# A change to a kernel

A Trainium2 kernel in raw Bass. Each change is traced through the code before it is run; then its result is given, and at the end why.

## The inputs

From the reference program:

~~~python
kernel_name = 'mk_xattn_ffn_d1_seqx_r8_9e84fe'
~~~

The reference program's inputs, by name, type and shape:

~~~text
x: float32 [4, 256, 256]
ctx_1024: float32 [4, 256, 128]
L0_xattn_Wq: float32 [256, 2048]
L0_xattn_Wk: float32 [128, 2048]
L0_xattn_Wv: float32 [128, 2048]
L0_xattn_Wo: float32 [2048, 256]
L0_xattn_gq: float32 [128]
L0_xattn_gk: float32 [128]
L0_ffn_W_fc: float32 [1024, 256]
L0_ffn_W_proj: float32 [256, 1024]
~~~

## The kernel

This version passes the check below. Parts that the changes do not touch are left out, as marked.

~~~python
import concourse.bass as bass
from concourse import mybir
from contextlib import ExitStack
def xattn_ffn(nc, x, ctx, Wq, Wk, Wv, Wo, gq, gk, W_fc, W_proj, out):
    f32 = mybir.dt.float32
    f32r = mybir.dt.float32r
    bf16 = mybir.dt.bfloat16
    ALU = mybir.AluOpType
    ACT = mybir.ActivationFunctionType
    AX = mybir.AxisListType
    P = 128
    B, SQ, DIM = x.shape
    SKV, CD = ctx.shape[1:]
    D = gq.shape[0]
    H = Wq.shape[1] // D
    HID = W_fc.shape[0]
    GROUP = 64
    NT = B * SQ // P
    KC = DIM // P
    HT = HID // P
    HALF = B * SQ // 2
    QT = SQ // P
    KT = SKV // P
    T4 = HALF // P
    PAIRS = H // 2
    STEPS = B * PAIRS
    UT = 2 * KT
    NG = 2 * KC * HID // GROUP
    SG = NG // STEPS
    EPS = 1e-5
    EPS_F = 2.0 ** -23
    CLIP = 1.00117176771164e-08
# ... lines 33 to 35 left out
    flat3 = "p a b -> p (a b)"
    es = ExitStack()
    with es:
        def sb(name, shape, dt=f32):
            return es.enter_context(nc.sbuf_tensor(name, shape, dt))
        def sem(name):
            return es.enter_context(nc.semaphore(name))
# ... lines 43 to 54 left out
        ones = sb("ones", [P, 1])
# ... lines 56 to 67 left out
        WvT = sb("WvT", [P, H, CD])
# ... lines 69 to 85 left out
        ksq = sb("ksq", [P, UT, D])
# ... lines 87 to 89 left out
        kn = sb("kn", [P, UT, D])
# ... lines 91 to 95 left out
        qv = sb("qv", [P, UT])
        fq = sb("fq", [P, UT])
        mx = [sb(f"mx{u}", [P, QT]) for u in range(2)]
        nb = [sb(f"nb{u}", [P, QT]) for u in range(2)]
        su = [sb(f"su{u}", [P, QT]) for u in range(2)]
        rs = [sb(f"rs{u}", [P, QT]) for u in range(2)]
        Pr = [sb(f"Pr{u}", [P, QT, SKV]) for u in range(2)]
        PTh = [sb(f"PTh{u}", [P, KT, SQ], f32r) for u in range(2)]
        PTl = [sb(f"PTl{u}", [P, KT, SQ], f32r) for u in range(2)]
        Oh = [sb(f"Oh{u}", [P, SQ], f32r) for u in range(2)]
        Ol = [sb(f"Ol{u}", [P, SQ], f32r) for u in range(2)]
        hr = [Pr[0][:, :, :].rearrange(flat3), Pr[1][:, :, :].rearrange(flat3)]
        hs = [kn[:, :, :].rearrange(flat3), ksq[:, :, :].rearrange(flat3)]
        h4 = [qsq[:, :, :].rearrange(flat3), Wor[:, H // 2:H // 2 + 2, :].rearrange(flat3)]
        ha = ct[:, :, :].rearrange(flat3).rearrange("p (g t) -> p g t", g=2)
        fv = sb("fv", [P, NT])
        fr = sb("fr", [P, NT])
        yo = xn
        def bank(name):
            return es.enter_context(nc.psum_tensor(name, [P, 512], f32))
        bA = bank("bA")
        bB = bank("bB")
        bS = [bank("bS0"), bank("bS1")]
        bT = [bank("bT0"), bank("bT1")]
        bO = bank("bO")
        bY = bank("bY")
# ... lines 122 to 143 left out
        exp_done = [sem("exp_done0"), sem("exp_done1")]
        red_done = sem("red_done"); kv_done = sem("kv_done"); kn_done = sem("kn_done"); ql_done = sem("ql_done")
        ptl_done = [sem("ptl_done0"), sem("ptl_done1")]
# ... lines 147 to 149 left out
        rec_done = [sem("rec_done0"), sem("rec_done1")]
        pn_done = [sem("pn_done0"), sem("pn_done1")]
        rk_done = sem("rk_done"); fq_done = sem("fq_done"); x1_done = sem("x1_done")
        f1_done = sem("f1_done"); hr_done = sem("hr_done"); hs_done = sem("hs_done")
        sh_done = sem("sh_done"); sl_done = sem("sl_done"); h4_done = sem("h4_done"); ha_done = sem("ha_done")
        f2_done = sem("f2_done"); fs_done = sem("fs_done"); fv_done = sem("fv_done"); fr_done = sem("fr_done")
        yo_done = sem("yo_done")
        WWsteps = H // 2
        TURNS_C = NT * CD // 512
        turn_banks = [bS[0], bS[1], bT[0], bY, bS[0], bS[1]]
        wv_banks = [bS[0], bS[1], bT[0], bO]
        ww_banks = [bT[0], bO, bT[1], bY]
        wt_banks = [bS[0], bS[1], bT[0], bT[1]]
        x2_banks = [bO, bY, bT[0], bT[1]]
        sTh = WWh[:, :, :].rearrange(flat3).rearrange("p (j t) -> p j t", j=HT)
        sTl = WWl[:, :, :].rearrange(flat3).rearrange("p (j t) -> p j t", j=HT)
        h_banks = [bA, bB, bS[0]]
        f_banks = [[bS[1], bO], [bY, bT[0]]]
        fs_bank = bT[1]
        def known(n):
            return isinstance(n, int)
        block = es.enter_context(nc.Block())
        @block.sync
        def _(sp):
            def load_k(n, pair):
                if not known(n) or n >= 1:
                    sp.wait_ge(wk_done, n)
                sp.dma_start(Wkr[:, :, :].rearrange(flat3), Wk[:, bass.ds(2 * D * pair, 2 * D)]).then_inc(s_wk, 16)
            def load_q(n, pair):
                if not known(n) or n >= 1:
                    sp.wait_ge(wq_done, n)
                sp.dma_start(Wqr[:, :, :, :].rearrange("p c u d -> p c (u d)"),
                             Wq.rearrange("(c p) n -> p c n", p=P)[:, :, bass.ds(2 * D * pair, 2 * D)]).then_inc(s_wq, 16)
            sp.dma_start(xt[:, 0:QT, :], x_v[:, 0:QT, :]).then_inc(s_x[0], 16)
            sp.dma_start(ct[:, :, :], ctx_v).then_inc(s_c, 16)
            load_k(0, 0)
            load_q(0, 0)
            sp.dma_start(xt[:, QT:NT, :], x_v[:, QT:NT, :]).then_inc(s_x[1], 16)
            sp.dma_start(Wvr[:, :, :], Wv.rearrange("p (h d) -> p h d", d=D)).then_inc(s_wv, 16)
            for m in range(2):
                hs_ = slice(m * H // 2, (m + 1) * H // 2)
                sp.dma_start(Wor[:, hs_, :], Wo.rearrange("(h p) n -> p h n", p=P)[:, hs_, :]).then_inc(s_wo[m], 16)
                if m == 0:
                    load_k(1, 1)
                    load_q(1, 1)
            sp.dma_start(fpr[:, 0:NG // 2, :].rearrange(flat3).rearrange("p (j d) -> p j d", j=HT),
                         W_fc.rearrange("(j p) d -> p j d", p=P)).then_inc(s_ffn, 16)
            sp.dma_start(fpr[:, NG // 2:NG, :].rearrange(flat3).rearrange("p (t h) -> p t h", t=KC),
                         W_proj.rearrange("(t p) h -> p t h", p=P)).then_inc(s_ffn, 16)
            for b in range(B):
                f = b * PAIRS
                with sp.Fori(f + (0 if b else 2), f + PAIRS) as n:
                    load_k(n, n - f)
                    load_q(n, n - f)
            for n in range(4):
                sp.wait_ge(yo_done, n + 1)
                sp.dma_start(out_v[:, 2 * n:2 * n + 2, :], yo[:, 2 * n:2 * n + 2, :]).then_inc(s_out, 16)
            sp.wait_ge(s_out, 64)
        @block.gpsimd
        def _(gp):
            gp.memset(mhalf[:, :], -0.5).then_inc(s_mh, 1)
            gp.memset(ones[:, :], 1.0).then_inc(s_const, 1)
            gp.memset(ident[:, :], 0.0).then_inc(s_const0, 1)
            gp.memset(identb[:, :], 0.0).then_inc(s_const0, 1)
# ... lines 214 to 217 left out
            gp.wait_ge(s_mh, 1)
            def split(n, src, loaded, hi, lo, used, hi_done, done):
                if not known(n) or n >= 1:
                    gp.wait_ge(used, n)
                gp.wait_ge(loaded, 16 * (n + 1))
                gp.sem_inc(s_own, 1)
                gp.tensor_scalar(hi, src, 1.0, 1.0, ALU.mult, ALU.mult).then_inc(hi_done, 1)
                gp.wait_ge(hi_done, n + 1)
                gp.sem_inc(s_own, 1)
                gp.tensor_tensor(lo, src, hi.bitcast(f32), ALU.subtract).then_inc(done, 1)
            def split_q(n):
                flat = "p c u d -> p (c u d)"
                split(n, Wqr[:, :, :, :].rearrange(flat), s_wq, Wqh[:, :, :, :].rearrange(flat),
                      Wql[:, :, :, :].rearrange(flat), q_done, wqh_done, wq_done)
            def split_k(n):
                split(n, Wkr[:, :, :].rearrange(flat3), s_wk, Wkh[:, :, :].rearrange(flat3),
                      Wkl[:, :, :].rearrange(flat3), k_done, wkh_done, wk_done)
            def rsqrt_k(n):
                gp.wait_ge(kv_done, n + 1)
                gp.tensor_tensor(rk[:, :], kv[:, :], mhalf[:, 0:UT], ALU.pow).then_inc(rk_done, 1)
            def rsqrt_q(n):
                gp.wait_ge(qv_done, n + 1)
                gp.tensor_tensor(fq[:, :], qv[:, :], mhalf[:, 0:UT], ALU.pow).then_inc(fq_done, 1)
            def rsqrt_ln(call, b, rows=1):
                s = slice(b * QT, (b + rows) * QT)
                gp.wait_ge(s_lnv, call)
                gp.tensor_tensor(rstd[:, s], lnv[:, s], mhalf[:, 0:QT * rows], ALU.pow).then_inc(s_rstd, 1)
            def norm_p(n):
                gp.wait_ge(rec_done[0], n + 1)
                gp.sem_inc(s_own, 1)
                for t in range(QT):
                    last = gp.tensor_scalar(Pr[0][:, t, :], Pr[0][:, t, :], rs[0][:, t:t + 1], 1.0,
                                            ALU.mult, ALU.mult)
                last.then_inc(pn_done[0], 1)
            def ternary(i):
                gp.wait_ge(t_pn, i + 1)
                gp.tensor_tensor(wpos[:, :, :], wpos[:, :, :], wneg[:, :, :], ALU.subtract).then_inc(t_dif, 1)
                gp.wait_ge(t_dif, i + 1)
                gp.sem_inc(s_own, 1)
                gp.tensor_tensor(wt[:, bass.ds(SG * i, SG), :], wpos[:, :, :],
                                 gsr[:, :].unsqueeze(2).broadcast_to([P, SG, GROUP]), ALU.mult).then_inc(t_done, 1)
            rsqrt_ln(1, 0)
            split_k(0)
# ... lines 261 to 268 left out
            split_k(2)
            def body(i, ln=None):
                if not known(i) or i + 3 < STEPS:
                    split_k(i + 3)
                if not known(i) or i + 1 < STEPS:
                    rsqrt_q(i + 1)
                if not known(i) or i + 2 < STEPS:
                    split_q(i + 2)
                    rsqrt_k(i + 2)
                if not known(i) or i + 1 < STEPS:
                    norm_p(i + 1)
                ternary(i)
                if ln is not None:
                    rsqrt_ln(ln + 3, ln)
            for b in range(B):
                f = b * PAIRS
                body(f, ln=b - 1 if b else None)
                with gp.Fori(f + 1, f + PAIRS if b < B - 1 else STEPS - 3) as i:
                    body(i)
            for i in range(STEPS - 3, STEPS):
                body(i)
            rsqrt_ln(B + 2, B - 1)
            for g in range(2):
                for j in range(HT):
                    m = g * HT + j
                    gp.wait_ge(h4_done, m + 1)
                    if j == 0:
                        gp.tensor_copy(ha[:, g, :], h4[m % 2]).then_inc(ha_done, 1)
                    else:
                        gp.wait_ge(ha_done, m)
                        gp.tensor_tensor(ha[:, g, :], ha[:, g, :], h4[m % 2], ALU.add).then_inc(ha_done, 1)
                gp.wait_ge(fv_done, g + 1)
                gp.tensor_tensor(fr[:, g * T4:(g + 1) * T4], fv[:, g * T4:(g + 1) * T4], mhalf[:, 0:T4],
                                 ALU.pow).then_inc(fr_done, 1)
        @block.scalar
        def _(act):
            act.dma_start(gqt[:, :], gq.rearrange("(p o) -> p o", o=1)).then_inc(s_g, 16)
            act.dma_start(gkt[:, :], gk.rearrange("(p o) -> p o", o=1)).then_inc(s_g, 16)
            def turned(n):
                act.wait_ge(s_turn, n + 1)
                if n < TURNS_C:
                    dst = cTh[:, 4 * n:4 * n + 4, :]
                else:
                    dst = xTh[:, n - TURNS_C, :, :]
                act.activation(dst.rearrange(flat3), turn_banks[n][:, :], ACT.Copy).then_inc(s_th, 1)
            def k_square(n):
                act.wait_ge(k_done, n + 1)
                act.activation(ksq[:, :, :].rearrange(flat3), bB[:, :], ACT.Square).then_inc(ksq_done, 1)
            def q_parts(n):
                act.wait_ge(q_done, n + 1)
                act.activation(qsq[:, :, :].rearrange(flat3), bA[:, :], ACT.Square).then_inc(qsq_done, 1)
                act.activation(qh[:, :, :].rearrange(flat3), bA[:, :], ACT.Copy).then_inc(qh_done, 1)
            def pt_hi(i, u):
                act.wait_ge(pt_done[u], i + 1)
                act.activation(PTh[u][:, :, :].rearrange(flat3), bT[u][:, :], ACT.Copy).then_inc(pth_done[u], 1)
            def k_hi(n):
                act.wait_ge(kt_done, n + 1)
                act.activation(kh[:, :, :].rearrange(flat3), bT[1][:, :], ACT.Copy, scale=gg[:, 0:1]).then_inc(kh_done, 1)
            def o_hi(i, u):
                act.wait_ge(av_done, 2 * i + u + 1)
                act.activation(Oh[u][:, :], bO[:, u * SQ:(u + 1) * SQ], ACT.Copy).then_inc(oh_done, 1)
            def exps(n, u):
                act.wait_ge(nb_done[u], n + 1)
                for t in range(QT):
                    last = act.activation(Pr[u][:, t, :], bS[u][:, t * SKV:(t + 1) * SKV], ACT.Exp,
                                          bias=nb[u][:, t:t + 1], scale=fq[:, QT * u + t:QT * u + t + 1],
                                          accum_out=su[u][:, t:t + 1])
                last.then_inc(exp_done[u], 1)
            def norm_p(i):
                act.wait_ge(rec_done[1], i + 1)
                for t in range(QT):
                    last = act.activation(Pr[1][:, t, :], Pr[1][:, t, :], ACT.Copy, scale=rs[1][:, t:t + 1])
                last.then_inc(pn_done[1], 1)
            def ternary(i):
                act.wait_ge(s_ffn, 32)
                act.activation(wb[:, bass.ds(SG * i, SG), :].rearrange(flat3),
                               fpr[:, bass.ds(SG * i, SG), :].rearrange(flat3), ACT.Copy, scale=2.0).then_inc(t_wb, 1)
                act.wait_ge(t_wb, i + 1)
                for k in range(SG):
                    last = act.activation(wabs[:, k, :], wb[:, bass.ds(SG * i + k, 1), :].rearrange(flat3), ACT.Abs,
                                          accum_out=gsum[:, bass.ds(SG * i + k, 1)])
                last.then_inc(t_sum, 1)
            def wv_copy(n):
                act.wait_ge(s_wvT, n + 1)
                act.activation(WvT[:, 4 * n:4 * n + 4, :].rearrange(flat3), wv_banks[n][:, :], ACT.Copy).then_inc(s_wvc, 1)
            def ww_hi(n):
                act.wait_ge(s_ww, n + 1)
                act.activation(WWh[:, 2 * n:2 * n + 2, :].rearrange(flat3), ww_banks[n % 4][:, :],
                               ACT.Copy).then_inc(s_wwh, 1)
            act.wait_ge(s_c, 16)
            act.activation(ch[:, :, :], ct[:, :, :], ACT.Copy).then_inc(s_ch, 1)
            for n in range(TURNS_C + 1):
                turned(n)
# ... lines 362 to 379 left out
            ww_hi(7)
            def body(i):
                ahead = not known(i) or i + 1 < STEPS
                if ahead:
                    q_parts(i + 1)
                    k_hi(i + 1)
                pt_hi(i, 0)
                if not known(i) or i + 2 < STEPS:
                    k_square(i + 2)
                norm_p(i)
                ternary(i)
                o_hi(i, 0)
                pt_hi(i, 1)
                if ahead:
                    exps(i + 1, 0)
                o_hi(i, 1)
                if ahead:
                    exps(i + 1, 1)
            with act.Fori(0, STEPS - 2) as i:
                body(i)
            body(STEPS - 2)
            body(STEPS - 1)
            def weights(n):
                act.wait_ge(s_wt, n + 1)
                act.activation((w1T[:, n, :] if n < 2 else w2T[:, 4 * (n - 2):4 * (n - 2) + 4, :].rearrange(flat3)),
                               wt_banks[n][:, :].bitcast(bf16), ACT.Copy).then_inc(s_wtc[0], 1)
            def turned_2(b):
                act.wait_ge(s_turn, TURNS_C + B + b + 1)
                act.activation(xTh[:, b, :, :].rearrange(flat3), x2_banks[b][:, :], ACT.Copy).then_inc(s_th, 1)
            weights(0)
            turned_2(0)
            turned_2(1)
            weights(2)
            for m in range(2 * HT):
                if m == 2:
                    turned_2(2)
                    turned_2(3)
                act.wait_ge(f1_done, m + 1)
                act.activation(hr[m % 2], h_banks[m % 3][:, :], ACT.Relu).then_inc(hr_done, 1)
                act.wait_ge(hr_done, m + 1)
                if m >= 2:
                    act.wait_ge(sl_done, m - 1)
                act.activation(hs[m % 2], hr[m % 2], ACT.Square).then_inc(hs_done, 1)
                act.wait_ge(hs_done, m + 1)
                if m >= 2:
                    act.wait_ge(ha_done, m - 1)
                act.activation(h4[m % 2], hs[m % 2], ACT.Square).then_inc(h4_done, 1)
        @block.tensor
        def _(pe):
            def three(dst, sth, stl, mvh, mvl, start, stop, **kw):
                pe.matmul(dst, sth, mvh, start=start, stop=False, **kw)
                pe.matmul(dst, sth, mvl, start=False, stop=False, **kw)
                return pe.matmul(dst, stl, mvh, start=False, stop=stop, **kw)
            def turn_x(dst, b):
                for c in range(KC):
                    for t in range(QT):
                        last = pe.transpose(dst[:, (QT * c + t) * P:(QT * c + t + 1) * P],
                                            xn[:, QT * b + t, c * P:(c + 1) * P], ident[:, :])
                last.then_inc(s_turn, 1)
            def keys(n, b):
                pe.wait_ge(wk_done, n + 1)
                if not known(n) or n >= 1:
                    pe.wait_ge(kn_done, n)
                for t in range(KT):
                    last = three(bB[:, t * 2 * D:(t + 1) * 2 * D], cTh[:, KT * b + t, :], cTl[:, KT * b + t, :],
                                 Wkh[:, :, :].rearrange(flat3), Wkl[:, :, :].rearrange(flat3), True, True)
                last.then_inc(k_done, 1)
            def queries(n, b):
                pe.wait_ge(wq_done, n + 1)
                if not known(n) or n >= 1:
                    pe.wait_ge(qv_done, n)
                for u in range(2):
                    for c in range(KC):
                        last = three(bA[:, u * SQ:(u + 1) * SQ], Wqh[:, c, u, :], Wql[:, c, u, :],
                                     xTh[:, b, c, :], xTl[:, b, c, :], c == 0, c == KC - 1)
                last.then_inc(q_done, 1)
            def turn_p(i, u):
                pe.wait_ge(pn_done[u], i + 1)
                if u == 1 and (not known(i) or i + 1 < STEPS):
                    pe.wait_ge(kl_done, i + 2)
                elif not known(i) or i >= 1:
                    pe.wait_ge(ptl_done[u], i)
                for t in range(QT):
                    for k in range(KT):
                        last = pe.transpose(bT[u][:, k * SQ + t * P:k * SQ + (t + 1) * P],
                                            Pr[u][:, t, k * P:(k + 1) * P], ident[:, :])
                last.then_inc(pt_done[u], 1)
            def turn_k(n):
                pe.wait_ge(kn_done, n + 1)
                if not known(n) or n >= 2:
                    pe.wait_ge(ptl_done[1], n - 1)
                for t in range(KT):
                    for u in range(2):
                        last = pe.transpose(bT[1][:, u * SKV + t * P:u * SKV + (t + 1) * P], kn[:, 2 * t + u, :], ident[:, :])
                last.then_inc(kt_done, 1)
            def project(i, u, pair, start=False):
                pe.wait_ge(ol_done, 2 * i + u + 1)
                for t in range(QT):
                    s = slice(t * P, (t + 1) * P)
                    last = three(bY[:, t * DIM:(t + 1) * DIM], Oh[u][:, s], Ol[u][:, s],
                                 WWh[:, bass.ds(2 * pair + u, 1), :].rearrange(flat3),
                                 WWl[:, bass.ds(2 * pair + u, 1), :].rearrange(flat3),
                                 start and t == 0, False, skip_group_check=True)
                last.then_inc(y_done, 1)
            def attend(i, u, b):
                pe.wait_ge(ptl_done[u], i + 1)
                for k in range(KT):
                    last = three(bO[:, u * SQ:(u + 1) * SQ], ch[:, KT * b + k, :], cl[:, KT * b + k, :],
                                 PTh[u][:, k, :], PTl[u][:, k, :], k == 0, k == KT - 1)
                last.then_inc(av_done, 1)
            def sums_q(n):
                pe.wait_ge(qsq_done, n + 1)
                pe.wait_ge(ql_done, n + 1)
                for j in range(UT):
                    u, t = divmod(j, QT)
                    last = pe.matmul(bA[:, j:j + 1], qsq[:, u, t * P:(t + 1) * P], ones[:, :], start=True, stop=True)
                last.then_inc(ssq_done, 1)
            def scores(n, u):
                pe.wait_ge(kl_done, n + 1)
                if not known(n) or n >= 1:
                    pe.wait_ge(exp_done[u], n)
                for t in range(QT):
                    s = slice(t * P, (t + 1) * P)
                    last = three(bS[u][:, t * SKV:(t + 1) * SKV], qh[:, u, s], ql[:, u, s], kh[:, u, :], kl[:, u, :],
                                 True, True)
                last.then_inc(s_done[u], 1)
# ... lines 506 to 512 left out
            turn_x(turn_banks[TURNS_C], 0)
            pe.wait_ge(s_tl, TURNS_C)
            keys(0, 0)
            pe.wait_ge(s_tl, TURNS_C + 1)
            queries(0, 0)
            pe.wait_ge(s_wv, 16)
# ... lines 519 to 522 left out
            def wv_wo(n):
# ... lines 524 to 529 left out
                if n == 3:
                    pe.wait_ge(s_tl, TURNS_C + 2)
                if n >= 4:
                    pe.wait_ge(s_wwl, n - 3)
# ... lines 534 to 546 left out
            wv_wo(3)
            pe.wait_ge(s_tl, TURNS_C + B)
            scores(0, 0)
            scores(0, 1)
            for n in range(4, WWsteps):
                wv_wo(n)
            def body(i, b, bn, bm, pair, before, start=False):
                ahead = not known(i) or i + 1 < STEPS
                if ahead:
                    queries(i + 1, bn)
                if known(i) and i == 0:
                    pe.wait_ge(s_wwl, WWsteps)
                    pe.wait_ge(s_cl, 1)
                if before is not None:
                    project(i - 1, 1, before)
                if ahead:
                    turn_k(i + 1)
                turn_p(i, 0)
                if not known(i) or i + 2 < STEPS:
                    keys(i + 2, bm)
                if ahead:
                    sums_q(i + 1)
                    scores(i + 1, 0)
                attend(i, 0, b)
                turn_p(i, 1)
                if ahead:
                    scores(i + 1, 1)
                if start and b:
                    pe.wait_ge(x1_done, b)
                project(i, 0, pair, start)
                attend(i, 1, b)
            for b in range(B):
                f = b * PAIRS
                body(f, b, b, b, 0, PAIRS - 1 if b else None, start=True)
                with pe.Fori(f + 1, f + PAIRS - 2) as i:
                    body(i, b, b, b, i - f, i - (f + 1))
                body(f + PAIRS - 2, b, b, b + 1, PAIRS - 2, PAIRS - 3)
                body(f + PAIRS - 1, b, b + 1, b + 1, PAIRS - 1, PAIRS - 2)
            pe.wait_ge(t_done, STEPS)
            for n in range(4):
                if n >= 2:
                    pe.wait_ge(ptl_done[n - 2], STEPS)
                dst = wt_banks[n][:, :].bitcast(bf16)
                for t in range(8):
                    if n < 2:
                        src = w1b[:, t, n * P:(n + 1) * P]
                    else:
                        j, c = 4 * (n - 2) + t // 2, t % 2
                        src = w2b[:, c, j * P:(j + 1) * P]
                    last = pe.transpose(dst[:, t * P:(t + 1) * P], src, identb[:, :])
                last.then_inc(s_wt, 1)
            project(STEPS - 1, 1, PAIRS - 1)
            def turn_x2(b):
                pe.wait_ge(s_xn, B + b + 1)
                if b == 0:
                    pe.wait_ge(ol_done, 2 * STEPS)
                if b == 1:
                    pe.wait_ge(x1_done, B)
                if b >= 2:
                    pe.wait_ge(s_wtc[b - 2], 2)
                turn_x(x2_banks[b], b)
            turn_x2(0)
            turn_x2(1)
            def up(m):
                g, j = divmod(m, HT)
                if m == 0:
                    pe.wait_ge(s_wtc[0], 1)
                    pe.wait_ge(s_wtc[1], 1)
                if j == 0:
                    pe.wait_ge(s_tl, TURNS_C + B + 2 * (g + 1))
                if m == 2:
                    pe.wait_ge(s_wtc[0], 1)
                if m >= 3:
                    pe.wait_ge(hr_done, m - 2)
                dst = h_banks[m % 3][:, :].rearrange("p (r t) -> p r t", r=2)
                for c in range(KC):
                    w = w1T[:, c, j * P:(j + 1) * P]
                    pe.matmul(dst, w, xTh[:, 2 * g:2 * g + 2, c, :], start=c == 0, stop=False)
                    last = pe.matmul(dst, w, xTl[:, 2 * g:2 * g + 2, c, :], start=False, stop=c == KC - 1)
                last.then_inc(f1_done, 1)
            def down(m):
                g, j = divmod(m, HT)
                pe.wait_ge(sl_done, m + 1)
                if m == 0:
                    for q in s_wtc:
                        pe.wait_ge(q, 2)
                    pe.wait_ge(s_tl, TURNS_C + B + 1)
                if m == HT:
                    pe.wait_ge(s_tl, TURNS_C + 2 * B)
                for t in range(T4):
                    dst = f_banks[g][t // 2][:, (t % 2) * DIM:(t % 2 + 1) * DIM]
                    s = slice(t * P, (t + 1) * P)
                    for part in (sTh, sTl):
                        last = pe.matmul(dst, part[:, j, s], w2T[:, j, :], start=j == 0 and t % 2 == 0 and part is sTh,
                                         stop=False, skip_group_check=True)
                last.then_inc(f2_done, 1)
            def sums_f(g):
                pe.wait_ge(ha_done, HT * (g + 1))
                for t in range(T4):
                    col = g * T4 + t
                    last = pe.matmul(fs_bank[:, col:col + 1], ha[:, g, t * P:(t + 1) * P], ones[:, :], start=True, stop=True)
                last.then_inc(fs_done, 1)
            up(0)
            up(1)
            turn_x2(2)
            turn_x2(3)
            for m in range(2 * HT):
                if m + 2 < 2 * HT:
                    up(m + 2)
                down(m)
                if m == HT + 1:
                    sums_f(0)
            sums_f(1)
        @block.vector
        def _(dve):
            def ln_stats(b, call, rows=1):
                ts = range(b * QT, (b + rows) * QT)
                for t in ts:
                    last = dve.bn_stats(stats[:, t, :], xt[:, t, :])
                last.then_inc(s_st, 1)
                dve.wait_ge(s_st, call)
                for t in ts:
                    last = dve.bn_aggr(mv[:, t, :], stats[:, t, :])
                last.then_inc(s_mv, 1)
                dve.wait_ge(s_mv, call)
                s = slice(b * QT, (b + rows) * QT)
                dve.tensor_scalar(lnv[:, s], mv[:, s, 1], EPS, None, ALU.add).then_inc(s_lnv, 1)
            def ln_norm(b, call, rows=1):
                dve.wait_ge(s_rstd, call)
                for t in range(b * QT, (b + rows) * QT):
                    last = dve.tensor_scalar(xn[:, t, :], xt[:, t, :], mv[:, t, 0:1], rstd[:, t:t + 1],
                                             ALU.subtract, ALU.mult)
                    if t % QT == QT - 1:
                        last.then_inc(s_xn, 1)
            def low(dst, src, hi):
                return dve.tensor_tensor(dst, src, hi.bitcast(f32), ALU.subtract)
            def turned(n):
                dve.wait_ge(s_th, n + 1)
                if n < TURNS_C:
                    s = slice(4 * n, 4 * n + 4)
                    low(cTl[:, s, :].rearrange(flat3), turn_banks[n][:, :], cTh[:, s, :].rearrange(flat3)).then_inc(s_tl, 1)
                else:
                    b = n - TURNS_C
                    low(xTl[:, b, :, :].rearrange(flat3), turn_banks[n][:, :],
                        xTh[:, b, :, :].rearrange(flat3)).then_inc(s_tl, 1)
            def var_k(n):
                dve.wait_ge(ksq_done, n + 1)
                dve.tensor_reduce(ssk[:, :], ksq[:, :, :], AX.X, ALU.add).then_inc(red_done, 1)
                dve.wait_ge(red_done, n + 1)
                dve.tensor_scalar(kv[:, :], ssk[:, :], 1.0 / D, EPS, ALU.mult, ALU.add).then_inc(kv_done, 1)
            def norm_k(n):
                dve.wait_ge(rk_done, n + 1)
                dve.tensor_tensor(kn[:, :, :], bB[:, :].rearrange("p (t d) -> p t d", t=UT),
                                  rk[:, :].unsqueeze(2).broadcast_to([P, UT, D]), ALU.mult).then_inc(kn_done, 1)
            def q_lo(n):
                dve.wait_ge(qh_done, n + 1)
                low(ql[:, :, :].rearrange(flat3), bA[:, :], qh[:, :, :].rearrange(flat3)).then_inc(ql_done, 1)
            def pt_lo(i, u):
                dve.wait_ge(pth_done[u], i + 1)
                low(PTl[u][:, :, :].rearrange(flat3), bT[u][:, :], PTh[u][:, :, :].rearrange(flat3)).then_inc(ptl_done[u], 1)
            def k_lo(n):
                dve.wait_ge(kh_done, n + 1)
                dve.scalar_tensor_tensor(kl[:, :, :].rearrange(flat3), bT[1][:, :], gg[:, 0:1],
                                         kh[:, :, :].rearrange(flat3).bitcast(f32),
                                         ALU.mult, ALU.subtract).then_inc(kl_done, 1)
            def o_lo(i, u):
                dve.wait_ge(oh_done, 2 * i + u + 1)
                low(Ol[u][:, :], bO[:, u * SQ:(u + 1) * SQ], Oh[u][:, :]).then_inc(ol_done, 1)
            def var_q(n):
                dve.wait_ge(ssq_done, n + 1)
                dve.tensor_scalar(qv[:, :], bA[:, 0:UT], EPS * D, None, ALU.add).then_inc(qv_done, 1)
            def maxes(n, u):
                dve.wait_ge(s_done[u], n + 1)
                dve.tensor_reduce(mx[u][:, :], bS[u][:, :].rearrange("p (t k) -> p t k", t=QT), AX.X,
                                  ALU.max).then_inc(mx_done[u], 1)
                dve.wait_ge(mx_done[u], n + 1)
                dve.wait_ge(fq_done, n + 1)
                dve.scalar_tensor_tensor(nb[u][:, :], mx[u][:, :], -1.0, fq[:, QT * u:QT * (u + 1)],
                                         ALU.mult, ALU.mult).then_inc(nb_done[u], 1)
            def recip(n, u):
                dve.wait_ge(exp_done[u], n + 1)
                dve.reciprocal(rs[u][:, :], su[u][:, :]).then_inc(rec_done[u], 1)
            def scale_t(i):
                dve.wait_ge(t_sum, i + 1)
                if not known(i) or i >= 1:
                    dve.wait_ge(t_done, i)
                dve.tensor_scalar(gsr[:, :], gsum[:, bass.ds(SG * i, SG)], 0.5 / GROUP, CLIP,
                                  ALU.mult, ALU.max).then_inc(t_scr, 1)
            def compare_t(i):
                dve.wait_ge(t_scr, i + 1)
                w2x = wb[:, bass.ds(SG * i, SG), :]
                scale = gsr[:, :].unsqueeze(2).broadcast_to([P, SG, GROUP])
                dve.tensor_tensor(wpos[:, :, :], w2x, scale, ALU.is_gt)
                dve.scalar_tensor_tensor(wneg[:, :, :], w2x, -1.0, scale, ALU.mult, ALU.is_gt).then_inc(t_pn, 1)
            def residual(b):
                dve.wait_ge(y_done, 2 * PAIRS * (b + 1))
                dst = xt[:, QT * b:QT * (b + 1), :].rearrange(flat3)
                dve.tensor_tensor(dst, bY[:, :], dst, ALU.add).then_inc(x1_done, 1)
                dve.wait_ge(x1_done, b + 1)
            dve.wait_ge(s_x[0], 16)
            ln_stats(0, 1)
            ln_norm(0, 1)
            dve.wait_ge(s_g, 32)
            dve.tensor_tensor(gg[:, :], gqt[:, :], gkt[:, :], ALU.mult).then_inc(s_gg, 1)
            for n in range(TURNS_C + 1):
                turned(n)
# ... lines 753 to 758 left out
            def ww_lo(n):
                dve.wait_ge(s_wwh, n + 1)
                s = slice(2 * n, 2 * n + 2)
                low(WWl[:, s, :].rearrange(flat3), ww_banks[n % 4][:, :], WWh[:, s, :].rearrange(flat3)).then_inc(s_wwl, 1)
            ww_lo(0)
            k_lo(0)
            ww_lo(1)
            var_q(0)
            dve.wait_ge(s_ch, 1)
            low(cl[:, :, :], ct[:, :, :], ch[:, :, :]).then_inc(s_cl, 1)
            for b in range(1, B):
                turned(TURNS_C + b)
# ... lines 771 to 777 left out
            for n in range(5, WWsteps):
                ww_lo(n)
            def body(i, left=None):
                ahead = not known(i) or i + 1 < STEPS
                further = not known(i) or i + 2 < STEPS
                if ahead:
                    norm_k(i + 1)
                    q_lo(i + 1)
                recip(i, 1)
                if ahead:
                    k_lo(i + 1)
                pt_lo(i, 0)
                if left is not None:
                    residual(left)
                if ahead:
                    var_q(i + 1)
                if further:
                    var_k(i + 2)
                if ahead:
                    maxes(i + 1, 0)
                o_lo(i, 0)
                pt_lo(i, 1)
                if ahead:
                    maxes(i + 1, 1)
                scale_t(i)
                compare_t(i)
                o_lo(i, 1)
                if ahead:
                    recip(i + 1, 0)
                if left is not None:
                    ln_stats(left, left + 3)
            for b in range(B):
                f = b * PAIRS
                body(f, left=b - 1 if b else None)
                end = f + PAIRS if b < B - 1 else STEPS - 2
                with dve.Fori(f + 1, end) as i:
                    body(i)
                if b:
                    ln_norm(b - 1, b + 2)
            body(STEPS - 2)
            body(STEPS - 1)
            def weights(n):
                dve.wait_ge(s_wt, n + 1)
                dve.tensor_copy((w1T[:, n, :] if n < 2 else w2T[:, 4 * (n - 2):4 * (n - 2) + 4, :].rearrange(flat3)),
                                wt_banks[n][:, :].bitcast(bf16)).then_inc(s_wtc[1], 1)
            def turned_2(b):
                dve.wait_ge(s_th, TURNS_C + B + b + 1)
                low(xTl[:, b, :, :].rearrange(flat3), x2_banks[b][:, :], xTh[:, b, :, :].rearrange(flat3)).then_inc(s_tl, 1)
            weights(1)
            residual(B - 1)
            turned_2(0)
            turned_2(1)
            weights(3)
            ln_stats(B - 1, B + 2)
            ln_norm(B - 1, B + 2)
            def finish(g):
                dve.wait_ge(fs_done, g + 1)
                dve.tensor_scalar(fv[:, g * T4:(g + 1) * T4], fs_bank[:, g * T4:(g + 1) * T4], 1.0 / HID, EPS_F,
                                  ALU.mult, ALU.add).then_inc(fv_done, 1)
                dve.wait_ge(fr_done, g + 1)
                dve.wait_ge(f2_done, HT * (g + 1))
                for t in range(T4):
                    src = f_banks[g][t // 2][:, (t % 2) * DIM:(t % 2 + 1) * DIM]
                    n = g * T4 + t
                    last = dve.scalar_tensor_tensor(yo[:, n, :], src, fr[:, n:n + 1], xt[:, n, :], ALU.mult, ALU.add)
                    if t % 2:
                        last.then_inc(yo_done, 1)
            for m in range(2 * HT):
                g, j = divmod(m, HT)
                if m == 2:
                    turned_2(2)
                    turned_2(3)
                dve.wait_ge(hs_done, m + 1)
                if g == 1:
                    dve.wait_ge(f2_done, j + 1)
                dve.tensor_copy(sTh[:, j, :], hs[m % 2]).then_inc(sh_done, 1)
                dve.wait_ge(sh_done, m + 1)
                low(sTl[:, j, :], hs[m % 2], sTh[:, j, :]).then_inc(sl_done, 1)
                if m == HT + 2:
                    finish(0)
            finish(1)
_INS = ['x', 'ctx_1024', 'L0_xattn_Wq', 'L0_xattn_Wk', 'L0_xattn_Wv', 'L0_xattn_Wo', 'L0_xattn_gq', 'L0_xattn_gk',
        'L0_ffn_W_fc', 'L0_ffn_W_proj']
def kernel(**inputs):
    import numpy as np
    import concourse.bacc as bacc
    from concourse import mybir
    from concourse.bass_utils import run_bass_kernel_spmd
    nc = bacc.Bacc("TRN2", target_bir_lowering=False, num_devices=1)
    arrays, args = {}, []
    for name in _INS:
        a = np.ascontiguousarray(inputs[name])
        arrays[f"in_{name}"] = a
        args.append(nc.dram_tensor(f"in_{name}", a.shape, mybir.dt.from_np(a.dtype), kind="ExternalInput").ap())
    args.append(nc.dram_tensor("out", arrays["in_x"].shape, mybir.dt.float32, kind="ExternalOutput").ap())
    xattn_ffn(nc, *args)
    r = run_bass_kernel_spmd(nc, [arrays], core_ids=[0])
    return r.results[0]["out"]
~~~

## The check

Each version is built for the chip and then run in the instruction-level simulator with its race detector on. The run must end, and the outputs must be finite and agree with the reference within bounds. A version can fail by a data race, a semaphore race, a deadlock, NaN or inf, wrong values, a read of memory that it has not written, or a refusal by the build. The simulator fills memory that was never written with NaN and refuses most reads of bytes that still belong to an earlier tile.

## Change 1, to the kernel above

~~~diff
--- before.py
+++ after.py
@@ -159,12 +159,12 @@
         turn_banks = [bS[0], bS[1], bT[0], bY, bS[0], bS[1]]
         wv_banks = [bS[0], bS[1], bT[0], bO]
         ww_banks = [bT[0], bO, bT[1], bY]
-        wt_banks = [bS[0], bS[1], bT[0], bT[1]]
-        x2_banks = [bO, bY, bT[0], bT[1]]
+        wt_banks = [bA, bB, bS[0], bS[1]]
+        x2_banks = [bS[0], bS[1], bT[0], bT[1]]
         sTh = WWh[:, :, :].rearrange(flat3).rearrange("p (j t) -> p j t", j=HT)
         sTl = WWl[:, :, :].rearrange(flat3).rearrange("p (j t) -> p j t", j=HT)
-        h_banks = [bA, bB, bS[0]]
-        f_banks = [[bS[1], bO], [bY, bT[0]]]
+        h_banks = [bA, bB, bO]
+        f_banks = [[bS[0], bS[1]], [bY, bT[0]]]
         fs_bank = bT[1]
         def known(n):
             return isinstance(n, int)
@@ -291,9 +291,11 @@
             for g in range(2):
                 for j in range(HT):
                     m = g * HT + j
+                    if m == 2 * HT - 1:
+                        break
                     gp.wait_ge(h4_done, m + 1)
                     if j == 0:
-                        gp.tensor_copy(ha[:, g, :], h4[m % 2]).then_inc(ha_done, 1)
+                        gp.tensor_scalar(ha[:, g, :], h4[m % 2], 1.0, 1.0, ALU.mult, ALU.mult).then_inc(ha_done, 1)
                     else:
                         gp.wait_ge(ha_done, m)
                         gp.tensor_tensor(ha[:, g, :], ha[:, g, :], h4[m % 2], ALU.add).then_inc(ha_done, 1)
@@ -398,7 +400,6 @@
             with act.Fori(0, STEPS - 2) as i:
                 body(i)
             body(STEPS - 2)
-            body(STEPS - 1)
             def weights(n):
                 act.wait_ge(s_wt, n + 1)
                 act.activation((w1T[:, n, :] if n < 2 else w2T[:, 4 * (n - 2):4 * (n - 2) + 4, :].rearrange(flat3)),
@@ -406,24 +407,42 @@
             def turned_2(b):
                 act.wait_ge(s_turn, TURNS_C + B + b + 1)
                 act.activation(xTh[:, b, :, :].rearrange(flat3), x2_banks[b][:, :], ACT.Copy).then_inc(s_th, 1)
-            weights(0)
-            turned_2(0)
-            turned_2(1)
-            weights(2)
-            for m in range(2 * HT):
-                if m == 2:
-                    turned_2(2)
-                    turned_2(3)
+            def relu(m):
                 act.wait_ge(f1_done, m + 1)
+                if m >= 2:
+                    act.wait_ge(hs_done, m - 1)
                 act.activation(hr[m % 2], h_banks[m % 3][:, :], ACT.Relu).then_inc(hr_done, 1)
-                act.wait_ge(hr_done, m + 1)
-                if m >= 2:
-                    act.wait_ge(sl_done, m - 1)
-                act.activation(hs[m % 2], hr[m % 2], ACT.Square).then_inc(hs_done, 1)
+            def hidden(m):
+                g, j = divmod(m, HT)
                 act.wait_ge(hs_done, m + 1)
+                if g == 1:
+                    act.wait_ge(f2_done, j + 1)
+                if m == HT - 1:
+                    act.wait_ge(y_done, 2 * STEPS)
+                act.activation(sTh[:, j, :], hs[m % 2], ACT.Copy).then_inc(sh_done, 1)
                 if m >= 2:
                     act.wait_ge(ha_done, m - 1)
                 act.activation(h4[m % 2], hs[m % 2], ACT.Square).then_inc(h4_done, 1)
+            last = STEPS - 1
+            ternary(last)
+            norm_p(last)
+            weights(0)
+            turned_2(0)
+            pt_hi(last, 0)
+            turned_2(1)
+            pt_hi(last, 1)
+            weights(2)
+            o_hi(last, 0)
+            relu(0)
+            o_hi(last, 1)
+            relu(1)
+            for m in range(2 * HT):
+                hidden(m)
+                if m + 2 < 2 * HT:
+                    relu(m + 2)
+                if m == 3:
+                    turned_2(2)
+                    turned_2(3)
         @block.tensor
         def _(pe):
             def three(dst, sth, stl, mvh, mvl, start, stop, **kw):
@@ -581,11 +600,19 @@
                 with pe.Fori(f + 1, f + PAIRS - 2) as i:
                     body(i, b, b, b, i - f, i - (f + 1))
                 body(f + PAIRS - 2, b, b, b + 1, PAIRS - 2, PAIRS - 3)
-                body(f + PAIRS - 1, b, b + 1, b + 1, PAIRS - 1, PAIRS - 2)
-            pe.wait_ge(t_done, STEPS)
-            for n in range(4):
+                if b < B - 1:
+                    body(f + PAIRS - 1, b, b + 1, b + 1, PAIRS - 1, PAIRS - 2)
+            last_step = STEPS - 1
+            def turn_w(n):
+                if n == 0:
+                    pe.wait_ge(t_done, STEPS // 2)
+                    pe.wait_ge(qv_done, STEPS)
+                if n == 1:
+                    pe.wait_ge(kn_done, STEPS)
+                if n == 2:
+                    pe.wait_ge(t_done, STEPS)
                 if n >= 2:
-                    pe.wait_ge(ptl_done[n - 2], STEPS)
+                    pe.wait_ge(s_tl, TURNS_C + B + n - 1)
                 dst = wt_banks[n][:, :].bitcast(bf16)
                 for t in range(8):
                     if n < 2:
@@ -595,27 +622,22 @@
                         src = w2b[:, c, j * P:(j + 1) * P]
                     last = pe.transpose(dst[:, t * P:(t + 1) * P], src, identb[:, :])
                 last.then_inc(s_wt, 1)
-            project(STEPS - 1, 1, PAIRS - 1)
             def turn_x2(b):
                 pe.wait_ge(s_xn, B + b + 1)
-                if b == 0:
-                    pe.wait_ge(ol_done, 2 * STEPS)
-                if b == 1:
-                    pe.wait_ge(x1_done, B)
-                if b >= 2:
-                    pe.wait_ge(s_wtc[b - 2], 2)
+                if b < 2:
+                    pe.wait_ge(exp_done[b], STEPS)
+                else:
+                    pe.wait_ge(ptl_done[b - 2], STEPS)
                 turn_x(x2_banks[b], b)
-            turn_x2(0)
-            turn_x2(1)
             def up(m):
                 g, j = divmod(m, HT)
-                if m == 0:
+                if m < 2:
                     pe.wait_ge(s_wtc[0], 1)
                     pe.wait_ge(s_wtc[1], 1)
                 if j == 0:
                     pe.wait_ge(s_tl, TURNS_C + B + 2 * (g + 1))
                 if m == 2:
-                    pe.wait_ge(s_wtc[0], 1)
+                    pe.wait_ge(ol_done, 2 * STEPS)
                 if m >= 3:
                     pe.wait_ge(hr_done, m - 2)
                 dst = h_banks[m % 3][:, :].rearrange("p (r t) -> p r t", r=2)
@@ -624,14 +646,29 @@
                     pe.matmul(dst, w, xTh[:, 2 * g:2 * g + 2, c, :], start=c == 0, stop=False)
                     last = pe.matmul(dst, w, xTl[:, 2 * g:2 * g + 2, c, :], start=False, stop=c == KC - 1)
                 last.then_inc(f1_done, 1)
+            project(last_step - 1, 1, PAIRS - 2)
+            turn_w(0)
+            turn_w(1)
+            turn_x2(0)
+            turn_p(last_step, 0)
+            turn_x2(1)
+            turn_p(last_step, 1)
+            attend(last_step, 0, B - 1)
+            up(0)
+            project(last_step, 0, PAIRS - 1)
+            attend(last_step, 1, B - 1)
+            turn_w(2)
+            up(1)
+            project(last_step, 1, PAIRS - 1)
+            turn_w(3)
             def down(m):
                 g, j = divmod(m, HT)
                 pe.wait_ge(sl_done, m + 1)
                 if m == 0:
                     for q in s_wtc:
                         pe.wait_ge(q, 2)
-                    pe.wait_ge(s_tl, TURNS_C + B + 1)
                 if m == HT:
+                    pe.wait_ge(x1_done, B)
                     pe.wait_ge(s_tl, TURNS_C + 2 * B)
                 for t in range(T4):
                     dst = f_banks[g][t // 2][:, (t % 2) * DIM:(t % 2 + 1) * DIM]
@@ -641,22 +678,30 @@
                                          stop=False, skip_group_check=True)
                 last.then_inc(f2_done, 1)
             def sums_f(g):
-                pe.wait_ge(ha_done, HT * (g + 1))
+                parts = [ha[:, g, :]]
+                if g == 0:
+                    pe.wait_ge(ha_done, HT)
+                else:
+                    pe.wait_ge(ha_done, 2 * HT - 1)
+                    pe.wait_ge(h4_done, 2 * HT)
+                    parts.append(h4[(2 * HT - 1) % 2])
                 for t in range(T4):
                     col = g * T4 + t
-                    last = pe.matmul(fs_bank[:, col:col + 1], ha[:, g, t * P:(t + 1) * P], ones[:, :], start=True, stop=True)
+                    for n, part in enumerate(parts):
+                        last = pe.matmul(fs_bank[:, col:col + 1], part[:, t * P:(t + 1) * P], ones[:, :],
+                                         start=n == 0, stop=n == len(parts) - 1)
                 last.then_inc(fs_done, 1)
-            up(0)
-            up(1)
-            turn_x2(2)
-            turn_x2(3)
             for m in range(2 * HT):
                 if m + 2 < 2 * HT:
                     up(m + 2)
+                if m == 2 * HT - 1:
+                    sums_f(1)
                 down(m)
+                if m == 2:
+                    turn_x2(2)
+                    turn_x2(3)
                 if m == HT + 1:
                     sums_f(0)
-            sums_f(1)
         @block.vector
         def _(dve):
             def ln_stats(b, call, rows=1):
@@ -815,7 +860,6 @@
                 if b:
                     ln_norm(b - 1, b + 2)
             body(STEPS - 2)
-            body(STEPS - 1)
             def weights(n):
                 dve.wait_ge(s_wt, n + 1)
                 dve.tensor_copy((w1T[:, n, :] if n < 2 else w2T[:, 4 * (n - 2):4 * (n - 2) + 4, :].rearrange(flat3)),
@@ -823,39 +867,62 @@
             def turned_2(b):
                 dve.wait_ge(s_th, TURNS_C + B + b + 1)
                 low(xTl[:, b, :, :].rearrange(flat3), x2_banks[b][:, :], xTh[:, b, :, :].rearrange(flat3)).then_inc(s_tl, 1)
-            weights(1)
-            residual(B - 1)
-            turned_2(0)
-            turned_2(1)
-            weights(3)
-            ln_stats(B - 1, B + 2)
-            ln_norm(B - 1, B + 2)
-            def finish(g):
+            def square(m):
+                dve.wait_ge(hr_done, m + 1)
+                if m >= 2:
+                    dve.wait_ge(h4_done, m - 1)
+                dve.tensor_tensor(hs[m % 2], hr[m % 2], hr[m % 2], ALU.mult).then_inc(hs_done, 1)
+            def square_lo(m):
+                dve.wait_ge(sh_done, m + 1)
+                low(sTl[:, m % HT, :], hs[m % 2], sTh[:, m % HT, :]).then_inc(sl_done, 1)
+            def mean_square(g):
                 dve.wait_ge(fs_done, g + 1)
                 dve.tensor_scalar(fv[:, g * T4:(g + 1) * T4], fs_bank[:, g * T4:(g + 1) * T4], 1.0 / HID, EPS_F,
                                   ALU.mult, ALU.add).then_inc(fv_done, 1)
+            def finish(g, half):
                 dve.wait_ge(fr_done, g + 1)
                 dve.wait_ge(f2_done, HT * (g + 1))
-                for t in range(T4):
-                    src = f_banks[g][t // 2][:, (t % 2) * DIM:(t % 2 + 1) * DIM]
-                    n = g * T4 + t
+                for t in range(2):
+                    src = f_banks[g][half][:, t * DIM:(t + 1) * DIM]
+                    n = g * T4 + 2 * half + t
                     last = dve.scalar_tensor_tensor(yo[:, n, :], src, fr[:, n:n + 1], xt[:, n, :], ALU.mult, ALU.add)
-                    if t % 2:
-                        last.then_inc(yo_done, 1)
-            for m in range(2 * HT):
-                g, j = divmod(m, HT)
-                if m == 2:
+                last.then_inc(yo_done, 1)
+            last_step = STEPS - 1
+            recip(last_step, 1)
+            scale_t(last_step)
+            compare_t(last_step)
+            weights(1)
+            turned_2(0)
+            pt_lo(last_step, 0)
+            turned_2(1)
+            pt_lo(last_step, 1)
+            o_lo(last_step, 0)
+            square(0)
+            o_lo(last_step, 1)
+            square(1)
+            square_lo(0)
+            residual(B - 1)
+            ln_stats(B - 1, B + 2)
+            weights(3)
+            square(2)
+            square_lo(1)
+            ln_norm(B - 1, B + 2)
+            for m in range(2, 2 * HT):
+                if m + 1 < 2 * HT:
+                    square(m + 1)
+                square_lo(m)
+                if m == 4:
                     turned_2(2)
                     turned_2(3)
-                dve.wait_ge(hs_done, m + 1)
-                if g == 1:
-                    dve.wait_ge(f2_done, j + 1)
-                dve.tensor_copy(sTh[:, j, :], hs[m % 2]).then_inc(sh_done, 1)
-                dve.wait_ge(sh_done, m + 1)
-                low(sTl[:, j, :], hs[m % 2], sTh[:, j, :]).then_inc(sl_done, 1)
                 if m == HT + 2:
-                    finish(0)
-            finish(1)
+                    mean_square(0)
+                if m == HT + 4:
+                    finish(0, 0)
+                if m == HT + 5:
+                    finish(0, 1)
+            mean_square(1)
+            finish(1, 0)
+            finish(1, 1)
 _INS = ['x', 'ctx_1024', 'L0_xattn_Wq', 'L0_xattn_Wk', 'L0_xattn_Wv', 'L0_xattn_Wo', 'L0_xattn_gq', 'L0_xattn_gk',
         'L0_ffn_W_fc', 'L0_ffn_W_proj']
 def kernel(**inputs):
~~~

### Trace

1. The diff, hunk by hunk.
- Bank tables: `wt_banks` = bA, bB, bS0, bS1; `x2_banks` = bS0, bS1, bT0, bT1; `h_banks` = bA, bB, bO; `f_banks[0]` = bS0, bS1.
- gpsimd: the last `ha` addition (m = 15) is dropped, and the j == 0 copy becomes a `tensor_scalar`.
- scalar: `body(STEPS - 1)` is removed. Its parts are interleaved with `weights`, `turned_2`, `relu` and a new `hidden` (writes sTh and h4).
- tensor: the last attention step is unrolled among `turn_w`, `turn_x2` and `up`. The guards use t_done, qv_done, kn_done, s_tl, exp_done, ptl_done and ol_done.
- tensor FFN loop: `down` waits change, `sums_f(1)` adds h4[1] as a second part and moves before `down(15)`, and `turn_x2(2)`, `turn_x2(3)` move.
- vector: `body(STEPS - 1)` is unrolled, squares move here from scalar, and `finish` is split.

2. Sizes. The views filling 512-wide banks give QT = KT = 2, D = 128, SQ = SKV = 256, DIM = 256, KC = 2. Four x2 banks and six turn banks give B = 4 and TURNS_C = 2. T4 = 4. `w2T[:, 4 * (n - 2):...]` for n = 2, 3 gives HT = 8, and WWh viewed as 8 x 512 gives H = 16. So PAIRS = 8, STEPS = 32, NG = 64, SG = 2.

3. State when each engine leaves `body(30)`. Tensor has issued queries(31), turn_k(31), sums_q(31), scores(31, 0), scores(31, 1), attend(30, 0), attend(30, 1) and project(30, 0). Scalar has issued exps(31, 0) and exps(31, 1), and `o_hi` for steps 0..30, so oh_done can reach 62. Vector has issued `o_lo` for steps 0..30, so ol_done can reach 62, and recip(31, 0).

4. Is bA free for turn_w(0)? Its wait `pe.wait_ge(qv_done, STEPS)` needs 32, and var_q(31) is the 32nd, reading bA last. qsq, qh and ql reads precede it, since sums_q(31) waited for qsq_done and ql_done. t_done 16 covers 16 * 2 = 32 groups, which is exactly the W_fc half. For turn_w(1), kn_done 32 comes from norm_k(31), the last reader of bB. Both are free and both waits are reachable.

5. turn_x2(0) into bS0 waits s_xn 5 and exp_done[0] 32. s_xn reaches 4 in the prologue and 5, 6, 7 from the three `ln_norm(b - 1, b + 2)` calls. exps(31, 0) gives the 32nd exp_done, and it follows maxes(31, 0) through nb_done. turn_x2(1) needs 6 and exp_done[1] 32, likewise supplied.

6. turn_p(31, 0) waits pn_done[0] 32, from gpsimd norm_p(31) in its body(30), and ptl_done[0] 31. turn_p(31, 1) waits pn_done[1] 32, from scalar `norm_p(last)`, whose rec_done[1] 32 comes from vector `recip(last_step, 1)`. Its `elif` branch asks ptl_done[1] 31, supplied by pt_lo(30, 1). No cycle so far: scalar order is ternary(31), norm_p(31), weights(0), turned_2(0), pt_hi(31, 0), turned_2(1), pt_hi(31, 1). Tensor order is turn_w(0), turn_w(1), turn_x2(0), turn_p(31, 0), turn_x2(1), turn_p(31, 1), a match.

7. Vector over the same stretch: scale_t(31) needs t_sum 32 from scalar ternary(31) and t_done 31. compare_t(31) feeds gpsimd's ternary(31). weights(1) needs s_wt 2. turned_2(0) waits `TURNS_C + B + b + 1` = 7 on s_th, and the first scalar turned_2 makes it 7. pt_lo(31, 0), turned_2(1) and pt_lo(31, 1) follow. Then comes `o_lo(last_step, 0)`, waiting oh_done 63.

8. attend(31, 0) waits ptl_done[0] 32 and writes the low half of bO. project(30, 1) waited ol_done 62, so no reader remains. up(0) waits s_wtc[0] 1, s_wtc[1] 1 and s_tl 8: 6 from the prologue plus two turned_2. It writes bA after weights(0) read it. Both complete.

9. Next on tensor is `project(last_step, 0, PAIRS - 1)`, beginning `pe.wait_ge(ol_done, 2 * i + u + 1)` = 63. Only `o_lo` increments ol_done, and it stands at 62. The 63rd is o_lo(31, 0), held on oh_done 63. Only `o_hi` increments oh_done, also at 62. Where is o_hi(31, 0) in scalar's stream? After pt_hi(31, 1) the lines are `weights(2)` and then `o_hi(last, 0)`.

10. What does weights(2) need? `act.wait_ge(s_wt, n + 1)` = 3. s_wt is incremented by `last.then_inc(s_wt, 1)` in turn_w alone, and turn_w(0) and turn_w(1) give 2. The third is turn_w(2), placed on tensor after project(31, 0) and attend(31, 1). Could scalar pass its wait and reach o_hi? Each engine takes its own stream in order, and the Trainium skill's PSUM page calls the ScalarE queue strict FIFO. The tensor engine's reordering pulls only weight loads ahead and does not carry turn_w(2) over a stalled project.

11. The cycle is closed: scalar weights(2) -> tensor turn_w(2) -> tensor project(31, 0) -> vector o_lo(31, 0) -> scalar o_hi(31, 0), behind weights(2). Final values: s_wt 2, oh_done 62, ol_done 62. gpsimd, after its ternary(31), stops in rsqrt_ln waiting for the last statistics, and sync stops on yo_done 1. The omitted lines (wv_wo partly) lie in the prologue, and the stuck counters' final increments are all printed.

12. Remaining places, briefly. hidden(j) overwrites WWh pair j: pairs 0..6 are last read by projects issued before up(0), and j = 7 waits y_done 64. relu(0) overwrites Pr[0] after f1_done 1, behind both turn_p calls. kn, ksq and qsq have their last readers before that too. down(0) into bS0 and bS1 waits both s_wtc at 2. up(2) into bO waits ol_done 64. gpsimd `tensor_scalar` on SBUF with immediates is a form used in `split`. Dropping m = 15 leaves ha_done at 15, matching `2 * HT - 1`, and h4[1] holds the missing part. The declarations of w1T and w2T are left out, so their aliasing is not judged.

13. Weighing. No printed access before the stall is unordered, and no new operand looks illegal. The cycle depends on no timing, since the four waits are fixed by stream order, so it is met on every schedule. The forecast is that the run stops in the last attention step with scalar, tensor and vector waiting on one another.

Verdict before the run: it deadlocks (chance of passing: 3 in 100).

### Result

The version deadlocked.

~~~text
DeadlockException: Deadlock detected!
simulate(): machine quiescent with 50 timeline(s) still parked — deadlock:
  core 0 I-133: parked on SemWait { wait: SyncWait { sync_type: semaphore, id: 194, ant_name: Some("yo_done"), wait_mode: sem_ge_imm, wait_value: Some(1), wait_reg: None }, receive_overhead_ns: 0 }
  core 0 I-2640: parked on SemWait { wait: SyncWait { sync_type: semaphore, id: 170, ant_name: Some("ol_done"), wait_mode: sem_ge_imm, wait_value: Some(63), wait_reg: None }, receive_overhead_ns: 29 }
  core 0 I-3556: parked on SemWait { wait: SyncWait { sync_type: semaphore, id: 160, ant_name: Some("oh_done"), wait_mode: sem_ge_imm, wait_value: Some(63), wait_reg: None }, receive_overhead_ns: 7 }
~~~

## Trying a fix

Steps 9 to 11 found it. `I-2640` on `ol_done` 63 is tensor's `project(last_step, 0, PAIRS - 1)`, `I-3556` on `oh_done` 63 is vector's `o_lo(last_step, 0)`, and `I-133` on `yo_done` 1 is sync. Scalar's `weights(2)`, ahead of `o_hi(last, 0)`, closes the cycle.

~~~diff
--- before.py
+++ after.py
@@ -432,8 +432,8 @@
             turned_2(1)
             pt_hi(last, 1)
-            weights(2)
             o_hi(last, 0)
             relu(0)
             o_hi(last, 1)
+            weights(2)
             relu(1)
             for m in range(2 * HT):
~~~

Scalar now follows tensor's order: `attend(last_step, 0, B - 1)`, `up(0)`, `attend(last_step, 1, B - 1)`, `turn_w(2)`, `up(1)`. Both `o_hi` calls feed `ol_done` 63 and 64 without needing `s_wt` 3. `down(0)` still waits for `s_wtc` 2, so the later write of `w2T` stays guarded. The FFN waits traced onward close no second cycle. What remains is a race there that the stall hid, or aliasing in the left-out declarations of `w1T` and `w2T`. Chance of passing: 85 in 100.

The patched version failed with a data race.

~~~text
RaceCondition: Single-core race (core 0)
WRITE(ksq) without proper synchronization with prior op READ(ksq) which is DVE instruction #689, but this WRITE is only synchronized with DVE instructions through #687.
Prior Instruction I-3581 : DVE TensorTensor wait:S[sh_done]>=2 out=[dt.float32r@WWl_set+512:[[4096, 128], [1, 512]]] in=[dt.float32@ksq_set:[[512, 128], [1, 512]], dt.float32@WWh_set+512:[[4096, 128], [1, 512]]] op=AluOpType.subtract  update:S[sl_done]++1
Current Instruction I-3587 : DVE TensorTensor wait:S[h4_done]>=2 out=[dt.float32@ksq_set:[[512, 128], [1, 512]]] in=[dt.float32@Pr1_set:[[512, 128], [1, 512]], dt.float32@Pr1_set:[[512, 128], [1, 512]]] op=AluOpType.mult  update:S[hs_done]++1
~~~

### A second try, on top of the first

The first fault is gone: all three engines passed the stall, and a race that it hid shows. Prior `I-3581`, waiting `sh_done` 2, is `square_lo(1)` reading `hs[1]`, which is `ksq`. Current `I-3587`, waiting `h4_done` 2, is `square(3)`, writing `hs[1]`. In `square(m)`, `h4_done` m - 1 proves only that scalar's `hidden(m - 2)` has read the buffer. Vector's own reader is `square_lo(m - 2)`, whose increment is `sl_done` m - 1, and nothing waits for it there. The change moved the square to vector without scalar's old `act.wait_ge(sl_done, m - 1)`. The loop repeats the slip for later m, and `square(2)` has it too, masked likely by the waits of `residual` and `ln_stats`. One wait in `square` covers all.

~~~diff
--- before.py
+++ after.py
@@ -872,4 +872,5 @@
                 if m >= 2:
                     dve.wait_ge(h4_done, m - 1)
+                    dve.wait_ge(sl_done, m - 1)
                 dve.tensor_tensor(hs[m % 2], hr[m % 2], hr[m % 2], ALU.mult).then_inc(hs_done, 1)
             def square_lo(m):
~~~

`square_lo(m - 2)` always precedes `square(m)` in vector's stream, so the new wait asks only for an increment already issued and adds no cycle. `square(3)` then asks `sl_done` 2, the increment of the read named in the message. The other reused buffers, `hr`, `h4`, `sTh`, `sTl` and the banks, have waits that reach their last readers. The risk left is an ordering in the tail after `square(3)` that has not yet run, or a wrong value. Chance of passing: 86 in 100.

The patched version passed the check.

The run confirms both patches together: scalar, tensor and vector pass the old stall, and the `sl_done` wait orders each `square` after the read it needs. It was not run on a chip. The patch cures both faults. The first hunk alone ended in the race; the second was not run without the first. Together they move `weights(2)` behind `relu(0)` and the two `o_hi` calls, add one wait to `square`, and leave the rest of the interleaving standing.

## Why change 1 failed

The rule for the first fault comes from the code and the Trainium skill's PSUM page: the ScalarE queue is strict FIFO, and TensorE matmuls keep program order. A chip would therefore hang too (not run). Before the change, the whole of `body(STEPS - 1)`, with both `o_hi` calls, preceded scalar's first `weights` call.

The second fault has its own rule, which the check applies: an engine's place in its own stream does not count as order between one compute instruction's read and a later compute instruction's write of one buffer. A wait or an explicit drain has to cover the read, the wait by the read's own increment or by one ordered after it. The message shows that the check found no such order; it does not show a wrong value on a chip. Before the change vector only read `hs`; scalar wrote it behind its wait for `sl_done`.

The trace in hindsight. The forecast was right. Steps 9 to 11 decided it. One slip in step 13: "the four waits are fixed by stream order". The cycle has three semaphore waits, on s_wt 3, ol_done 63 and oh_done 63, joined by stream order. Step 5's "s_xn reaches 4 in the prologue" rests partly on left-out lines, since only `ln_norm(0, 1)` is printed there. The first result confirms that tensor got as far as the ol_done 63 wait, so the earlier guards are met, but it settles nothing about the feed-forward accesses beyond the stall. The later runs do: step 12 did not look at the reuse of `hs` by `square`, which raced once the stall was gone, and the patched version passes the check.

To carry over. When a last loop trip is unrolled and interleaved with new work on several engines, list each engine's order and check that no wait for the new work stands before an increment that the producer of that work needs first. When a write moves to another engine, list the buffer's readers again, those on the new engine included, and see that a wait, direct or through another increment, or for the new engine's own reads an explicit drain, orders the write after each.
